# Sync-queue ordering for the table padding and the value reloads in a pre-norm attention plus routed-expert layer

A Trainium2 kernel in raw Bass, reviewed for correctness before it was run.

## The reference

~~~python
import numpy as np
import jax
import jax.numpy as jnp
def _softmax(x, axis=-1):
    return jax.nn.softmax(x, axis=axis)
def _gelu(x):
    return jax.nn.gelu(x, approximate=True)
def _silu(x):
    return jax.nn.silu(x)
def _sigmoid(x):
    return jax.nn.sigmoid(x)
def _layernorm(x, axis=-1, eps=1e-05):
    m = jnp.mean(x, axis=axis, keepdims=True)
    v = jnp.var(x, axis=axis, keepdims=True)
    return (x - m) / jnp.sqrt(v + eps)
def _scatter_add(tgt, idx, src, axis=0):
    return tgt.at[idx].add(src)
def _segment_sum(src, seg, n):
    return jax.ops.segment_sum(src, seg, n)
kernel_name = 'mk_seq_preln_d1_jaxref_r8_7dae99'
def setup_inputs(seed: int=0):
    np.random.seed(seed)
    _w = jnp.asarray
    def _L0_attn_setup():
        import jax, jax.numpy as jnp
        import numpy as np
        import math
        DIM_EMB = 128
        DIM_QK = 128
        DIM_V = 128
        NORM_FACT = 1.0 / math.sqrt(DIM_EMB)
        key = jax.random.key(seed)
        k0, k1, k2, k3 = jax.random.split(key, 4)
        x = jax.random.normal(k0, (4, 512, DIM_EMB), dtype=jnp.float32)
        s = 1.0 / math.sqrt(DIM_EMB)
        Wq = jax.random.uniform(k1, (DIM_QK, DIM_EMB), jnp.float32, -s, s)
        Wk = jax.random.uniform(k2, (DIM_QK, DIM_EMB), jnp.float32, -s, s)
        Wv = jax.random.uniform(k3, (DIM_V, DIM_EMB), jnp.float32, -s, s)
        return {'x': x, 'Wq': Wq, 'Wk': Wk, 'Wv': Wv}
    _L0_attn_in = _L0_attn_setup()
    def _L0_ffn_setup():
        import jax, jax.numpy as jnp
        import numpy as np
        B, S, D, E = (4, 256, 128, 8)
        H = 2 * D
        key = jax.random.key(seed)
        ks = jax.random.split(key, 7)
        s_d = 1.0 / np.sqrt(D)
        s_h = 1.0 / np.sqrt(H)
        return {'x': jax.random.normal(ks[0], (B, S, D), dtype=jnp.float32), 'w_router': jax.random.normal(ks[1], (D, E), dtype=jnp.float32) * s_d, 'b_router': jnp.zeros((E,), dtype=jnp.float32), 'w1': jax.random.normal(ks[2], (E, D, H), dtype=jnp.float32) * s_d, 'b1': jnp.zeros((E, H), dtype=jnp.float32), 'w2': jax.random.normal(ks[3], (E, H, D), dtype=jnp.float32) * s_h, 'b2': jnp.zeros((E, D), dtype=jnp.float32)}
    _L0_ffn_in = _L0_ffn_setup()
    _d = {'L0_attn_x': _L0_attn_in['x'], 'L0_attn_Wq': _L0_attn_in['Wq'], 'L0_attn_Wk': _L0_attn_in['Wk'], 'L0_attn_Wv': _L0_attn_in['Wv'], 'L0_ffn_w_router': _L0_ffn_in['w_router'], 'L0_ffn_b_router': _L0_ffn_in['b_router'], 'L0_ffn_w1': _L0_ffn_in['w1'], 'L0_ffn_b1': _L0_ffn_in['b1'], 'L0_ffn_w2': _L0_ffn_in['w2'], 'L0_ffn_b2': _L0_ffn_in['b2']}
    _x0 = _d['L0_attn_x']
    _d['L0_attn_x'] = jax.random.normal(jax.random.fold_in(jax.random.key(seed), 1), (4, 1024, 128), dtype=_x0.dtype)
    del _x0
    return _d
def reference(L0_attn_x, L0_attn_Wq, L0_attn_Wk, L0_attn_Wv, L0_ffn_w_router, L0_ffn_b_router, L0_ffn_w1, L0_ffn_b1, L0_ffn_w2, L0_ffn_b2):
    def _L0_attn_ref(x, Wq, Wk, Wv):
        import jax, jax.numpy as jnp
        import numpy as np
        import math
        DIM_EMB = 128
        DIM_QK = 128
        DIM_V = 128
        NORM_FACT = 1.0 / math.sqrt(DIM_EMB)
        q = jnp.einsum('bne,de->bnd', x, Wq)
        k = jnp.einsum('bne,de->bnd', x, Wk)
        v = jnp.einsum('bne,de->bnd', x, Wv)
        logits = jnp.einsum('bnd,bmd->bnm', q, k)
        score = jax.nn.softmax(logits, axis=-1) * NORM_FACT
        att = jnp.einsum('bnm,bmv->bnv', score, v)
        return att
    def _L0_ffn_ref(x, w_router, b_router, w1, b1, w2, b2):
        import jax, jax.numpy as jnp
        import numpy as np
        B, S, D, E = (4, 256, 128, 8)
        H = 2 * D
        scores = jax.nn.softmax(x @ w_router + b_router, axis=2)
        expert_probs = jnp.max(scores, axis=2)
        expert_idx = jnp.argmax(scores, axis=2)
        h = jax.nn.relu(jnp.einsum('bsd,edh->ebsh', x, w1) + b1[:, None, None, :])
        y = jnp.einsum('ebsh,ehd->ebsd', h, w2) + b2[:, None, None, :]
        onehot = jax.nn.one_hot(expert_idx, E, dtype=x.dtype)
        out = jnp.einsum('ebsd,bse->bsd', y, onehot)
        return out * expert_probs[..., None]
    x = L0_attn_x
    x = x + _L0_attn_ref(_layernorm(x, axis=-1), L0_attn_Wq, L0_attn_Wk, L0_attn_Wv)
    x = x + _L0_ffn_ref(_layernorm(x, axis=-1), L0_ffn_w_router, L0_ffn_b_router, L0_ffn_w1, L0_ffn_b1, L0_ffn_w2, L0_ffn_b2)
    return x
_drawn_inputs = setup_inputs
def setup_inputs(seed=0):
    import zlib
    import numpy as np
    out = dict(_drawn_inputs(seed))
    spreads = {'L0_ffn_b_router': (0.0, 0.1), 'L0_ffn_b1': (0.0, 0.305), 'L0_ffn_b2': (0.0, 0.1)}
    factors = {}
    for name, (base, spread) in spreads.items():
        noise = np.random.default_rng([zlib.crc32(name.encode()), seed]).standard_normal(out[name].shape)
        drawn = base * np.exp(spread * noise) if base else spread * noise
        out[name] = jnp.asarray(drawn.astype(out[name].dtype))
    for name, factor in factors.items():
        out[name] = (out[name] * factor).astype(out[name].dtype)
    return out
~~~

## The kernel before

This version deadlocked:

~~~text
DeadlockException: Deadlock detected!
simulate(): machine quiescent with 26 timeline(s) still parked — deadlock:
  core 0 I-1160: parked on SemWait { wait: SyncWait { sync_type: semaphore, id: 121, ant_name: Some("xT_hi"), wait_mode: sem_ge_imm, wait_value: Some(3), wait_reg: None }, receive_overhead_ns: 7 }
  core 0 I-1162: parked on DeviceAcquire { device: Engine { engine: DVE, component: WAIT_STAGE }, role: OTHER, parts: DeviceParts { mask: 65535, mode: 0 } }
  core 0 I-1164: parked on DeviceAcquire { device: Engine { engine: DVE, component: WAIT_STAGE }, role: OTHER, parts: DeviceParts { mask: 65535, mode: 0 } }
  core 0 I-1166: parked on DeviceAcquire { device: Engine { engine: DVE, component: WAIT_STAGE }, role: OTHER, parts: DeviceParts { mask: 65535, mode: 0 } }
  core 0 I-1168: parked on DeviceAcquire { device: Engine { engine: DVE, component: WAIT_STAGE }, role: OTHER, parts: DeviceParts { mask: 65535, mode: 0 } }
  core 0 I-1170: parked on DeviceAcquire { device: Engine { engine: DVE, component: WAIT_STAGE }, role: OTHER, parts: DeviceParts { mask: 65535, mode: 0 } }
  core 0 I-1172: parked on DeviceAcquire { device: Engine { engine: DVE, component: WAIT_STAGE }, role: OTHER, parts: DeviceParts { mask: 65535, mode: 0 } }
  core 0 I-1174: parked on DeviceAcquire { device: Engine { engine: DVE, component: WAIT_STAGE }, role: OTHER, parts: DeviceParts { mask: 65535, mode: 0 } }
[cut]
~~~

Parts that the change does not touch are left out, as marked.

~~~python
from contextlib import ExitStack
import concourse.bass as bass
from concourse import mybir
F32 = mybir.dt.float32
F32R = mybir.dt.float32r
BF16 = mybir.dt.bfloat16
I32 = mybir.dt.int32
ACT = mybir.ActivationFunctionType
ALU = mybir.AluOpType
AX = mybir.AxisListType
P = 128
EPS = 1e-5
ROUTE_STEPS = 27
def build_layer(nc, x, Wq, Wk, Wv, w_router, b_router, w1, b1, w2, b2, out):
    B, N, D = x.shape
    E, _, H = w1.shape
    T = 4
    G = T * P
    GROUPS = B * N // G
    PER_BATCH = N // G
    KC = N // P
    HC = H // P
    NORM = float(D) ** -0.5
    BLOCKS = (B * N - E) // P + E
    ROW = 2 * D + 4
    C_PROB, C_TOKEN, C_EXPERT = 2 * D, 2 * D + 1, 2 * D + 2
    NO_TOKEN = 1 << 20
    RING = 4
    BLOCKS_PEELED = RING - 1
# ... lines 30 to 34 left out
    table = nc.dram_tensor("expert_rows", (BLOCKS * P, ROW), F32, kind="Internal").ap()
    table_blocks = table.rearrange("(n p) c -> n p c", p=P)
    with ExitStack() as ctx:
        def sb(name, shape, dt=F32):
            return ctx.enter_context(nc.sbuf_tensor(name, shape, dt))
        def sem(name):
            return ctx.enter_context(nc.semaphore(name))
        x_all = sb("x_all", [P, GROUPS * T, D])
        keysT = sb("keysT", [P, 2, B * N], F32R)
        rows_hl = sb("rows_hl", [P, 2, GROUPS * T, D], F32R)
        values = sb("values", [P, 2, KC, D], F32R)
        probs = sb("probs", [P, 2 * T * N])
        qT = sb("qT", [P, 2, 2, G], F32R)
        probsT = sb("probsT", [P, 2, 2, G], F32R)
        xn = sb("xn", [P, 2, T, D])
        mixedT = sb("mixedT", [P, 2, G])
        pay = sb("pay", [P, 2, T, ROW])
        pay_i = pay[:, :, :, :].bitcast(I32)
        xn2T = sb("xn2T", [P, G])
        w1_sb = sb("w1_sb", [P, E, H])
        w2_sb = sb("w2_sb", [P, E, HC, D])
        b1_rep = sb("b1_rep", [P, E, H])
        b2_rep = sb("b2_rep", [P, E, D])
        wq_sb = sb("wq_sb", [P, D])
        wk_sb = sb("wk_sb", [P, D])
        wv_sb = sb("wv_sb", [P, D])
        wvT = sb("wvT", [P, D])
        m_hl = sb("m_hl", [P, 2, D], F32R)
        wr_sb = sb("wr_sb", [P, E])
        br_rep = sb("br_rep", [P, E])
        ident = sb("ident", [P, P])
        before_f = sb("before_f", [P, P])
        before = sb("before", [P, P], BF16)
        ones = sb("ones", [P, P], BF16)
        descend = sb("descend", [P, E])
        steps128 = sb("steps128", [P, T, E])
        tokens = sb("tokens", [P, GROUPS * T], I32)
        pad_rows = sb("pad_rows", [P, ROW])
        row_sum = sb("row_sum", [P, 2, T])
        weight = sb("weight", [P, 2, T])
        neg_max = sb("neg_max", [P, 2, T])
        stats1 = sb("stats1", [P, T, 6])
        mv1 = sb("mv1", [P, T, 2])
        rstd1 = sb("rstd1", [P, T])
        shift1 = sb("shift1", [P, T])
        stats2 = sb("stats2", [P, T, 6])
        mv2 = sb("mv2", [P, T, 2])
        newton = sb("newton", [P, 3, T])
        minus_half = sb("minus_half", [P, T])
        rstd2 = sb("rstd2", [P, T])
        shift2 = sb("shift2", [P, T])
        logit = sb("logit", [P, T, E])
        logit_max = sb("logit_max", [P, T])
        below = sb("below", [P, T, E])
        rank_key = sb("rank_key", [P, T, E])
        best_key = sb("best_key", [P, T])
        exps = sb("exps", [P, T, E])
        exp_sum = sb("exp_sum", [P, T])
        chosen = sb("chosen", [P, 2, T, E])
        chosen_b = sb("chosen_b", [P, T, E], BF16)
        counts = sb("counts", [P, T + 1, E])
        cap = sb("cap", [P, E])
        nxt = sb("nxt", [P, E])
        need = sb("need", [P, E])
        over = sb("over", [P, T, E])
        over2 = sb("over2", [P, 2, E])
        scan = sb("scan", [P, 4, 2 * E])
        fresh = sb("fresh", [P, E])
        delta = sb("delta", [P, E])
        moved = sb("moved", [P, E])
        room = sb("room", [P, E])
        place = sb("place", [P, T, E])
        place4 = sb("place4", [P, T, 4])
        place2 = sb("place2", [P, T, 2])
        place1 = sb("place1", [P, T])
        position = sb("position", [P, 2, T], I32)
        def probs_tile(parity, j):
            at = (parity * T + j) * N
            return probs[:, at:at + N]
        at = [0]
        def carve(n):
            at[0] += n
            return probs[:, at[0] - n:at[0]]
        block_in = [carve(ROW) for _ in range(RING)]
        block_T = [carve(P) for _ in range(2)]
        hidden = [carve(H) for _ in range(2)]
        hiddenT = [carve(H) for _ in range(2)]
        block_y = [carve(D) for _ in range(2)]
        block_out = [carve(D) for _ in range(RING)]
        ps_s = [ctx.enter_context(nc.psum_tensor(f"ps_s{n}", [P, N], F32)) for n in range(2)]
        ps_t = [ctx.enter_context(nc.psum_tensor(f"ps_t{n}", [P, G], F32)) for n in range(2)]
        ps_u = ctx.enter_context(nc.psum_tensor("ps_u", [P, G], F32))
        ps_m = ctx.enter_context(nc.psum_tensor("ps_m", [P, G], F32))
        x_in = [sem(f"x_in{n}") for n in range(3)]
        qk_in = sem("qk_in")
        v_in = sem("v_in")
        router_in = sem("router_in")
        experts_in = sem("experts_in")
        consts = sem("consts")
        passed = sem("passed")
        pads_ready = sem("pads_ready")
        table_padded = sem("table_padded")
        ident_ready = sem("ident_ready")
        m_psum = sem("m_psum")
        m_hi = sem("m_hi")
        m_lo = sem("m_lo")
        wvT_psum = sem("wvT_psum")
        wvT_ready = sem("wvT_ready")
        ln1 = sem("ln1")
        scale1 = sem("scale1")
        xn_ready = sem("xn_ready")
        xT_psum = sem("xT_psum")
        xT_hi = sem("xT_hi")
        xT_lo = sem("xT_lo")
        q_psum = sem("q_psum")
        q_hi = sem("q_hi")
        q_lo = sem("q_lo")
        rows_hi = sem("rows_hi")
        rows_lo = sem("rows_lo")
        values_in = [sem(f"values_in{n}") for n in range(2)]
        s_psum = sem("s_psum")
        max_ready = sem("max_ready")
        exp_ready = sem("exp_ready")
        weight_ready = sem("weight_ready")
        pT_psum = sem("pT_psum")
        pT_hi = sem("pT_hi")
        pT_lo = sem("pT_lo")
        mixed = sem("mixed")
        mixedT_ready = sem("mixedT_ready")
        att_psum = sem("att_psum")
        x1_ready = sem("x1_ready")
        ln2 = sem("ln2")
        xn2_ready = sem("xn2_ready")
        xn2T_psum = sem("xn2T_psum")
        xn2T_ready = sem("xn2T_ready")
        logit_psum = sem("logit_psum")
        pick = sem("pick")
        exps_ready = sem("exps_ready")
        prob_ready = sem("prob_ready")
        chosen_ready = sem("chosen_ready")
        counts_psum = sem("counts_psum")
        counts_ready = sem("counts_ready")
        numbered = sem("numbered")
        route = sem("route")
        rows_out = [sem(f"rows_out{n}") for n in range(2)]
        b_in = [sem(f"b_in{n}") for n in range(RING)]
        b_x_psum = sem("b_x_psum")
        b_xT = sem("b_xT")
        b_up = sem("b_up")
        b_hidden = sem("b_hidden")
        b_t_psum = sem("b_t_psum")
        b_relu = sem("b_relu")
        b_down = sem("b_down")
        b_biased = sem("b_biased")
        b_done = sem("b_done")
        b_out = [sem(f"b_out{n}") for n in range(RING)]
        def wait(eng, s, value):
            if not isinstance(value, int) or value > 0:
                eng.wait_ge(s, value)
        def apart(eng):
            eng.sem_inc(passed, 1)
        def parts(s, b):
            found = [2 * b + s + d for d in (0, -1, -2, 2)]
            return [v if not isinstance(v, int) or 0 <= v < GROUPS else None for v in found]
        LAST = GROUPS + 2
        LOOP_FROM, LOOP_TO = 1, (GROUPS - 2) // 2
        def pipeline(eng, step):
            for i in range(2 * LOOP_FROM):
                step(i % 2, i // 2)
            with eng.Fori(LOOP_FROM, LOOP_TO) as b:
                for s in range(2):
                    step(s, b)
            for i in range(2 * LOOP_TO, LAST):
                step(i % 2, i // 2)
        LN1_STEPS = 2 * T
        LN2_STEPS = 2 * T + 13
        PICK_STEPS = 6
        CONSTS = 5 + E + T + 1 + 3 + 1
        ps_in = lambda a: (ps_u, ps_m)[a % 2][:, 0:P]
        ps_up = lambda a: ps_s[a % 2][:, 0:H]
        ps_hidden = lambda a: ps_s[a % 2][:, G:G + H]
        ps_down = lambda a: ps_t[a % 2][:, 0:D]
        def number(a, n):
            return a + RING * n
        def uses(a, n):
            return a // RING + n
        def load_expert(eng, a):
            cell = block_in[a % RING][0:1, C_EXPERT:C_EXPERT + 1].bitcast(I32)
            return eng.value_load(cell, min_val=0, max_val=E - 1)
        def blocks(eng, step):
            for a in range(BLOCKS_PEELED):
                step(a, 0)
            with eng.Fori(0, (BLOCKS - BLOCKS_PEELED) // RING) as n:
                for a in range(BLOCKS_PEELED, BLOCKS_PEELED + RING):
                    step(a, n)
        block = ctx.enter_context(nc.Block())
        @block.sync
        def _(sp):
            sp.dma_start(x_all[:, 0:T, :], x_tiles[:, 0:T, :]).then_inc(x_in[0], 16)
            sp.dma_start(wq_sb[:, :], Wq).then_inc(qk_in, 16)
            sp.dma_start(wk_sb[:, :], Wk).then_inc(qk_in, 16)
            sp.dma_start(x_all[:, T:2 * T, :], x_tiles[:, T:2 * T, :]).then_inc(x_in[1], 16)
            sp.dma_start(wv_sb[:, :], Wv).then_inc(v_in, 16)
            sp.dma_start(wr_sb[:, :], w_router).then_inc(router_in, 16)
            sp.dma_start(br_rep[:, :], b_router.partition_broadcast(P)).then_inc(router_in, 16)
            sp.dma_start(x_all[:, 2 * T:, :], x_tiles[:, 2 * T:, :]).then_inc(x_in[2], 16)
            sp.wait_ge(pads_ready, 3)
            sp.dma_start(table.rearrange("(n p) c -> p n c", p=P),
                         pad_rows[:, :].unsqueeze(1).to_broadcast([P, BLOCKS, ROW])).then_inc(table_padded, 16)
            def load_values(b):
                for h in range(2):
                    sp.wait_ge(rows_lo, 2 * b + h + 1)
                    wait(sp, mixed, KC * (2 * b - 1) + T * h + T)
                    apart(sp)
                    sp.dma_start(values[:, :, T * h:T * h + T, :].bitcast(F32),
                                 rows_hl[:, :, bass.ds(b * KC + T * h, T), :].bitcast(F32)).then_inc(values_in[h], 16)
            load_values(0)
            sp.dma_start(w1_sb[:, :, :], w1.rearrange("e d h -> d e h")).then_inc(experts_in, 16)
            for c in range(HC):
                sp.dma_start(w2_sb[:, :, c, :], w2[:, c * P:(c + 1) * P, :].rearrange("e p d -> p e d"))\
                  .then_inc(experts_in, 16)
            sp.dma_start(b1_rep[:, :, :], b1.partition_broadcast(P)).then_inc(experts_in, 16)
            sp.dma_start(b2_rep[:, :, :], b2.partition_broadcast(P)).then_inc(experts_in, 16)
            with sp.Fori(1, B) as b:
                load_values(b)
            for n in range(2):
                sp.wait_ge(rows_out[n], 16 * T * GROUPS // 2)
            sp.wait_ge(pT_psum, KC * GROUPS)
            def load_block(a, n):
                wait(sp, b_out[a % RING], 16 * uses(a, n))
                apart(sp)
                rows = table_blocks[bass.ds(number(a, n), 1), :, :].rearrange("n p c -> p (n c)")
                sp.dma_start(block_in[a % RING], rows).then_inc(b_in[a % RING], 16)
            blocks(sp, load_block)
            for n in range(RING):
                sp.wait_ge(b_out[n], 16 * len(range(n, BLOCKS, RING)))
        @block.gpsimd
        def _(pool):
            pool.memset(ident[:, :], 0.0).then_inc(ident_ready, 1)
            pool.wait_ge(ident_ready, 1)
            pool.affine_select(out=ident[:, :], in_=ident[:, :], compare_op=ALU.not_equal, fill=1.0,
                               base=0, pattern=[[-1, P]], channel_multiplier=1).then_inc(ident_ready, 1)
            pool.memset(pad_rows[:, :], 0.0).then_inc(pads_ready, 1)
            pool.wait_ge(pads_ready, 1)
            pool.memset(pad_rows[:, C_TOKEN:C_TOKEN + 1].bitcast(I32), NO_TOKEN).then_inc(pads_ready, 1)
            pool.memset(before_f[:, :], 1.0).then_inc(consts, 1)
            pool.wait_ge(consts, 1)
            pool.affine_select(out=before_f[:, :], in_=before_f[:, :], compare_op=ALU.is_gt, fill=0.0,
                               base=0, pattern=[[1, P]], channel_multiplier=-1).then_inc(consts, 1)
            pool.wait_ge(consts, 2)
            pool.tensor_copy(before[:, :], before_f[:, :]).then_inc(consts, 1)
            pool.memset(ones[:, :], 1.0).then_inc(consts, 1)
            pool.memset(minus_half[:, :], -0.5).then_inc(consts, 1)
            for e in range(E):
                pool.memset(descend[:, e:e + 1], float(E - e)).then_inc(consts, 1)
            for j in range(T):
                pool.memset(steps128[:, j, :], float(P * j)).then_inc(consts, 1)
            pool.iota(tokens[:, :], pattern=[[P, GROUPS * T]], base=0, channel_multiplier=1).then_inc(consts, 1)
            for state in (cap, nxt, scan):
                pool.memset(state[:], 0.0).then_inc(consts, 1)
            pool.memset(pay[:, :, :, ROW - 1:ROW], 0.0).then_inc(consts, 1)
            pool.wait_ge(consts, CONSTS)
            def scale_rows(k):
                pool.wait_ge(ln1, LN1_STEPS * k + LN1_STEPS)
                wait(pool, xn_ready, T * k)
                apart(pool)
                pool.tensor_scalar(rstd1[:, :], mv1[:, :, 1], EPS, None, ALU.add).then_inc(scale1, 1)
                pool.wait_ge(scale1, 4 * k + 1)
                pool.tensor_tensor(rstd1[:, :], rstd1[:, :], minus_half[:, :], ALU.pow).then_inc(scale1, 1)
                pool.wait_ge(scale1, 4 * k + 2)
                pool.tensor_tensor(shift1[:, :], mv1[:, :, 0], rstd1[:, :], ALU.mult).then_inc(scale1, 1)
                pool.wait_ge(scale1, 4 * k + 3)
                apart(pool)
                pool.tensor_scalar(shift1[:, :], shift1[:, :], -1.0, None, ALU.mult).then_inc(scale1, 1)
            def split_rows(k, s):
                pool.wait_ge(rows_hi, k + 1)
                tiles = bass.ds(k * T, T)
                pool.tensor_tensor(rows_hl[:, 1, tiles, :], xn[:, s, :, :],
                                   rows_hl[:, 0, tiles, :].bitcast(F32), ALU.subtract).then_inc(rows_lo, 1)
            def number_rows(r, s, b):
                wait(pool, rows_out[s], (b - 1) * 16 * T)
                apart(pool)
                pool.tensor_copy(pay_i[:, s, :, C_TOKEN], tokens[:, bass.ds(r * T, T)]).then_inc(numbered, 1)
                pool.wait_ge(pick, PICK_STEPS * r + 5)
                apart(pool)
                pool.tensor_scalar(pay_i[:, s, :, C_EXPERT], best_key[:, :], -1.0, float(E),
                                   ALU.mult, ALU.add).then_inc(numbered, 1)
            def place_rows(r, s):
                done = [0]
                def then(ins, alone=False):
                    done[0] += 1
                    ins.then_inc(route, 1)
                    pool.wait_ge(route, r * ROUTE_STEPS + done[0])
                    if alone:
                        apart(pool)
                over_tiles = lambda v: v.unsqueeze(1).to_broadcast([P, T, E])
                tt = pool.tensor_tensor
                total = counts[:, T, :]
                ranks = counts[:, 0:T, :]
                pool.wait_ge(counts_ready, r + 1)
                pool.wait_ge(pick, PICK_STEPS * r + 6)
                then(tt(need[:, :], total, cap[:, :], ALU.subtract))
                then(tt(over[:, :, :], over_tiles(need[:, :]), steps128[:, :, :], ALU.subtract), alone=True)
                then(pool.tensor_scalar(over[:, :, :], over[:, :, :], 0.0, None, ALU.is_gt))
                then(tt(over2[:, :, :], over[:, 0:2, :], over[:, 2:4, :], ALU.add))
                then(tt(scan[:, 0, E:2 * E], over2[:, 0, :], over2[:, 1, :], ALU.add))
                for n in range(3):
                    then(tt(scan[:, n + 1, E - 1:2 * E], scan[:, n, E - 1:2 * E],
                            scan[:, n, E - 1 - (1 << n):2 * E - (1 << n)], ALU.add), alone=True)
                then(pool.tensor_scalar(fresh[:, :], scan[:, 3, E - 1:2 * E - 1], float(P), None, ALU.mult))
                then(tt(fresh[:, :], fresh[:, :], cap[:, :], ALU.subtract))
                then(tt(delta[:, :], fresh[:, :], nxt[:, :], ALU.subtract))
                then(tt(place[:, :, :], ranks, over_tiles(cap[:, :]), ALU.subtract), alone=True)
                then(pool.tensor_scalar(place[:, :, :], place[:, :, :], 0.0, None, ALU.is_ge))
                then(tt(place[:, :, :], place[:, :, :], over_tiles(delta[:, :]), ALU.mult))
                then(tt(place[:, :, :], place[:, :, :], ranks, ALU.add))
                then(tt(place[:, :, :], place[:, :, :], over_tiles(nxt[:, :]), ALU.add))
                then(tt(place[:, :, :], place[:, :, :], chosen[:, s, :, :], ALU.mult))
                then(tt(place4[:, :, :], place[:, :, 0:4], place[:, :, 4:8], ALU.add))
                then(tt(place2[:, :, :], place4[:, :, 0:2], place4[:, :, 2:4], ALU.add))
                then(tt(place1[:, :], place2[:, :, 0], place2[:, :, 1], ALU.add), alone=True)
                then(pool.tensor_copy(position[:, s, :], place1[:, :]))
                then(tt(moved[:, :], over[:, 0, :], delta[:, :], ALU.mult))
                then(tt(nxt[:, :], nxt[:, :], moved[:, :], ALU.add))
                then(tt(nxt[:, :], nxt[:, :], total, ALU.add), alone=True)
                then(pool.tensor_scalar(room[:, :], scan[:, 0, E:2 * E], float(P), None, ALU.mult))
                then(tt(cap[:, :], room[:, :], need[:, :], ALU.subtract))
                then(tt(scan[:, 0, E - 1:E], scan[:, 0, E - 1:E], scan[:, 3, 2 * E - 1:2 * E], ALU.add))
                assert done[0] == ROUTE_STEPS
                pool.wait_ge(numbered, 2 * r + 2)
                pool.wait_ge(xn2_ready, T * r + T)
                pool.wait_ge(x1_ready, T * r + T)
                pool.wait_ge(prob_ready, 2 * r + 2)
                apart(pool)
                for j in range(T):
                    pool.indirect_dma_start(
                        out=table[:, :], out_offset=bass.IndirectOffsetOnAxis(ap=position[:, s, j:j + 1], axis=0),
                        in_=pay[:, s, j, :], in_offset=None,
                        bounds_check=BLOCKS * P - 1, oob_is_err=False).then_inc(rows_out[s], 16)
            for k in range(2):
                scale_rows(k)
            for k in range(2):
                split_rows(k, k)
            pool.wait_ge(table_padded, 16)
            def step(s, b):
                g, p, r, k = parts(s, b)
                if k is not None:
                    scale_rows(k)
                if r is not None:
                    number_rows(r, s, b)
                if k is not None:
                    split_rows(k, s)
                if r is not None:
                    place_rows(r, s)
            pipeline(pool, step)
            def scatter_block(a, n):
                pool.wait_ge(b_done, number(a, n) + 1)
                apart(pool)
                pool.indirect_dma_start(
                    out=out_rows, in_=block_out[a % RING], in_offset=None,
                    out_offset=bass.IndirectOffsetOnAxis(
                        ap=block_in[a % RING][:, C_TOKEN:C_TOKEN + 1].bitcast(I32), axis=0),
                    bounds_check=B * N - 1, oob_is_err=False).then_inc(b_out[a % RING], 16)
            blocks(pool, scatter_block)
        @block.vector
        def _(dve):
            tt = dve.tensor_tensor
            def stats(src, bn, mv, count, base, part):
                if part in (0, None):
                    for j in range(T):
                        dve.bn_stats(out=bn[:, j, :], in_=src(j)).then_inc(count, 1)
                if part in (1, None):
                    for j in range(T):
                        dve.wait_ge(count, base + j + 1)
                        apart(dve)
                        dve.bn_aggr(out=mv[:, j, :], in_=bn[:, j, :]).then_inc(count, 1)
            def stats1_of(k, s, part=None):
                if part in (0, None):
                    if isinstance(k, int) and k < 2:
                        dve.wait_ge(x_in[k], 16)
                    else:
                        dve.wait_ge(x_in[2], 16)
                    wait(dve, scale1, 4 * k)
                stats(lambda j: x_all[:, bass.ds(k * T + j, 1), :].rearrange("p a d -> p (a d)"),
                      stats1, mv1, ln1, LN1_STEPS * k, part)
            def xT_lo_of(k):
                dve.wait_ge(xT_hi, k + 1)
                cols = bass.ds(k * G, G)
                tt(keysT[:, 1, cols], ps_m[:, :], keysT[:, 0, cols].bitcast(F32), ALU.subtract).then_inc(xT_lo, 1)
            def q_lo_of(k, s):
                dve.wait_ge(q_hi, k + 1)
                tt(qT[:, s, 1, :], ps_m[:, :], qT[:, s, 0, :].bitcast(F32), ALU.subtract).then_inc(q_lo, 1)
            stats1_of(0, 0)
            dve.wait_ge(m_hi, 1)
            tt(m_hl[:, 1, :], ps_t[0][:, 0:D], m_hl[:, 0, :].bitcast(F32), ALU.subtract).then_inc(m_lo, 1)
            xT_lo_of(0)
            stats1_of(1, 1)
            q_lo_of(0, 0)
            xT_lo_of(1)
            q_lo_of(1, 1)
            dve.wait_ge(router_in, 32)
            dve.wait_ge(consts, CONSTS)
            def step(s, b):
                g, p, r, k = parts(s, b)
                q = 1 - s
                def row_max(j):
                    if g is None:
                        return
                    dve.wait_ge(s_psum, T * g + j + 1)
                    wait(dve, exp_ready, T * (g - 2) + j + 1)
                    dve.tensor_reduce(out=neg_max[:, s, j:j + 1], in_=ps_s[j % 2][:, :], axis=AX.X,
                                      op=ALU.max, negate=True).then_inc(max_ready, 1)
                def lo(c):
# ... lines 448 to 581 left out
            def block_step(a, n):
                dve.wait_ge(b_in[a % RING], 16 * (uses(a, n) + 1))
                apart(dve)
                hidden_of(a, n, load_expert(dve, a))
                if a > 0:
# ... lines 587 to 703 left out
        def _(pe):
            HI_LO = ((0, 0), (0, 1), (1, 0))
# ... lines 706 to 881 left out
_INS = ['L0_attn_x', 'L0_attn_Wq', 'L0_attn_Wk', 'L0_attn_Wv', 'L0_ffn_w_router', 'L0_ffn_b_router',
        'L0_ffn_w1', 'L0_ffn_b1', 'L0_ffn_w2', 'L0_ffn_b2']
def kernel(**inputs):
# ... lines 885 to 890 left out
    for name in _INS:
        a = _np.ascontiguousarray(inputs[name])
        arrays[f"in_{name}"] = a
        args.append(nc.dram_tensor(f"in_{name}", a.shape, _mybir.dt.from_np(a.dtype), kind="ExternalInput").ap())
    shape = inputs['L0_attn_x'].shape
    out = nc.dram_tensor("out", shape, _mybir.dt.from_np(_np.dtype("float32")), kind="ExternalOutput").ap()
# ... lines 897 to 900 left out
~~~

## The change

The layer runs attention in a software pipeline over eight groups of 512 tokens. It then scatters each token's row into a table sorted by expert, and runs the expert network block by block from that table. This edit makes the sync queue's wait for the padding row match the two memsets that build it, so the table is pre-filled early and the Pool engine can enter its pipeline. It also puts a separating `apart(sp)` between the two waits that guard each reload of `values`.

~~~diff
--- before.py
+++ after.py
@@ -237,14 +237,15 @@
             sp.dma_start(wv_sb[:, :], Wv).then_inc(v_in, 16)
             sp.dma_start(wr_sb[:, :], w_router).then_inc(router_in, 16)
             sp.dma_start(br_rep[:, :], b_router.partition_broadcast(P)).then_inc(router_in, 16)
             sp.dma_start(x_all[:, 2 * T:, :], x_tiles[:, 2 * T:, :]).then_inc(x_in[2], 16)
-            sp.wait_ge(pads_ready, 3)
+            sp.wait_ge(pads_ready, 2)
             sp.dma_start(table.rearrange("(n p) c -> p n c", p=P),
                          pad_rows[:, :].unsqueeze(1).to_broadcast([P, BLOCKS, ROW])).then_inc(table_padded, 16)
             def load_values(b):
                 for h in range(2):
                     sp.wait_ge(rows_lo, 2 * b + h + 1)
+                    apart(sp)
                     wait(sp, mixed, KC * (2 * b - 1) + T * h + T)
                     apart(sp)
                     sp.dma_start(values[:, :, T * h:T * h + T, :].bitcast(F32),
                                  rows_hl[:, :, bass.ds(b * KC + T * h, T), :].bitcast(F32)).then_inc(values_in[h], 16)
~~~

## The check

The check is the build for the chip, then a run in the instruction-level simulator with its race detector on. The run must end, and the outputs must be finite and agree with the reference within bounds. The ways it can end:

A. it passes
B. a data race: two accesses to the same memory (SBUF, PSUM or DRAM) that nothing orders, a PSUM bank conflict among them
C. a semaphore race: a wait that different increments can meet, or an increment or clear that is not ordered with a wait and can change what the wait sees
D. deadlock or hang: instructions wait on each other for ever, whether the build finds the cycle, the simulator stops, or the run times out
E. NaN or inf turns up in an output or on the way
F. wrong values: finite, but they differ from the reference by more than the check allows
G. a read of memory that was never written or still holds another tile's data, or an access out of bounds
H. the build refuses the kernel: no space, an operand or instruction that the hardware rules do not allow, or a check of the builder such as low-precision accumulation
I. the chip stops the program with an error

## The review, before the run

**Cause of the earlier stop.** `pads_ready` has two increments in the whole visible program. They are the memset of `pad_rows` and the memset of its `C_TOKEN` column. The old `sp.wait_ge(pads_ready, 3)` could never pass, so `table_padded` stayed at 0 and Pool parked at `pool.wait_ge(table_padded, 16)` just before `pipeline(pool, step)`. `scale_rows(2)` lies behind that wait, so group 2 is never normalised and `xT_hi` stops at 2. The dump shows exactly that: `xT_hi`, wait value 3.

**New wait.** Value 2 means both memsets are complete, because the second is issued after `pool.wait_ge(pads_ready, 1)`. The padding DMA therefore reads a finished row, and no third memset is missing. Column `C_EXPERT` of a pad row is integer 0, a legal expert. `NO_TOKEN` is out of bounds for the final scatter, which drops the row through `bounds_check` with `oob_is_err=False`.

**Table in DRAM.** The padding DMA comes first, and Pool waits for `table_padded` before any scatter. The sync queue reads blocks only after `rows_out[n]` reaches 16·4·8/2 = 256. Four groups per parity with four scatters of 16 each give exactly 256.

**`values` reload.** Chunk h of batch b waits for `rows_lo` at 2b+h+1, which is group 2b+h, the group it copies. It then waits for `mixed` at 8(2b-1)+4h+4. For b=1 that is 12 and 16, the two halves of group 1, if PE counts one per key chunk. For b=0 the value is at most 0 and the wait is skipped. The high half in `rows_hl` is ordered through `rows_hi`, then Pool, then `rows_lo`. Nothing in batch b's wait needs batch b's own values, so no cycle appears.

**The added `apart(sp)`.** It increments `passed`, on which no visible line waits. It neither removes nor weakens a wait.

**Pipeline counts.** GROUPS=8, LAST=10, and the loop runs b=1,2. Index k ends at 7 inside the loop and is None from step 6. `CONSTS` is 22, and the listed Pool instructions make 22. `place_rows` has 27 steps, as `ROUTE_STEPS` says. `ln1` takes 8 per group and `scale1` takes 4, matching their waits.

**Pool read-after-write.** Each routing step waits on its own `route` increment before the next. The Trainium skill's GPSIMD Engine Reference asks for such a wait where another Q7 core wrote the data.

**Routing arithmetic.** The shifts 1, 2, 4 over nine entries leave entry 2E-1 without the carry, so adding it to `scan[:, 0, E-1]` is right. `fresh` uses entries E-1 to 2E-2, the exclusive starts. BLOCKS=39 covers the worst split of 4096 tokens over 8 experts.

**Block phase.** 3 peeled blocks plus 9·4 make 39. Ring uses are 10, 10, 10 and 9, as the final `b_out` waits compute. `block_in` overlays `probs`, and the load waits for `pT_psum` at 64, the last transpose. A slot is loaded again only after its `b_out`, and the scatter that raises it follows `b_done`.

**Shared DMA semaphores.** Four scatters share `rows_out[s]`, but every visible wait asks for the full multiple of 64, and the next set of that parity is issued after such a wait. The Trainium skill's DMA page warns about partial counts from transfers in flight together; full totals avoid that.

**Least trusted.** Most of the vector body and all of the PE and ACT programs are not shown. The stopped run never went past the first pipeline step, so the PSUM hand-overs on `ps_u`, `ps_m` and `ps_t`, the writes of `pay` and the reuse of `counts` and `best_key` in later steps are not exercised by it. A race there is the main remaining risk. Numerically, the high/low splits in the attention part look built for accuracy.

Chances: A 0.63, B 0.12, C 0.05, D 0.07, E 0.01, F 0.06, G 0.02, H 0.03, I 0.01.

Forecast: A

## The result

The version passed the check.

## Why

**The sync queue's gate.** The two printed increments of `pads_ready` are the memset of `pad_rows` and the memset of its `C_TOKEN` column. With `sp.wait_ge(pads_ready, 3)` the sync queue would stop for ever. With 2 it passes once both memsets are complete, because each raises the count by one on completion; `pool.wait_ge(pads_ready, 1)` between them keeps the zero fill from landing on the `C_TOKEN` column late.

**How the old wait reached the Vector queue.**
- In Pool's code order, `scale_rows` and `split_rows` for groups 0 and 1 come first. Then comes `pool.wait_ge(table_padded, 16)`, then `pipeline(pool, step)`.
- In step 0, `parts(0, 0)` gives k = 2, so `scale_rows(2)` lies behind that wait.
- On the sync queue, the padding DMA that raises `table_padded` lies behind the `pads_ready` wait. So Pool waited on the sync queue, which waited for an increment nobody made.
- So `scale_rows(2)` never ran. The stopped run shows a wait for `xT_hi` at 3, the value `xT_lo_of(2)` asks for; the code between `scale1` and `xT_hi` is not printed.

A wait of 1 would have been the opposite slip. The padding DMA could then read `pad_rows` while the `C_TOKEN` memset writes it. A pad row left with token 0 would be scattered onto output row 0 instead of being dropped by `bounds_check`. Not run.

**The place of the padding DMA.** It stands before `with sp.Fori(1, B) as b:`. There, `load_values(1)` needs `rows_lo` at 3, which Pool raises only after `table_padded`. Moving the DMA behind that loop would bring the deadlock back. Not run. `load_values(0)` needs only 1 and 2, which Pool raises before its `table_padded` wait.

**Reloads of `values`.** `sp.wait_ge(rows_lo, 2 * b + h + 1)` orders the copy after the split of group 2b+h; the last wait asks for 8, and eight groups are split. The `mixed` wait is -4 and 0 for b = 0, so it is skipped. It is 12 and 16 for b = 1, and 44 and 48 for b = 3. That matches eight increments a group; the code that raises `mixed` is not printed, but the race detector accepted the order.

**The table.** Pool's scatters come after `table_padded`. Block loads come after `rows_out[n]` reaches 16·4·8/2 = 256, which four groups of four scatters per parity supply exactly. `number_rows` waits for a full multiple of 64 before Pool writes its columns of a `pay` slot again; the code that fills the other columns is not printed.

**Slots over `probs`.** `block_in` overlays the attention probabilities, and `sp.wait_ge(pT_psum, KC * GROUPS)` holds the loads until count 64. Each ring slot is reloaded only after `wait(sp, b_out[a % RING], 16 * uses(a, n))`.

**What stays open.** Two lines were changed together, so the runs do not show whether the added `apart(sp)` was needed. It raises `passed`, on which no printed line waits. The PSUM hand-overs and the numerics of the engine programs that are not printed rest on the pass alone, with no margin given.

## On a chip

The simulator pass does not settle the routing choice on near ties or the softmax accuracy on silicon: the check shows no margin. That the semaphore orders also hold under a chip's real DMA and engine timing rests on the counts in the code; no chip run is shown.

## The review in hindsight

The forecast was right. The deciding step was counting the producers: "`pads_ready` has two increments in the whole visible program", followed by the chain through `table_padded` and `scale_rows(2)` to the wait on `xT_hi` at 3. Checking that 2 means both memsets are finished, rather than merely a value that can be reached, ruled out a race on `pad_rows` in place of the deadlock.

One statement went further than its support. "The stopped run never went past the first pipeline step" was given as fact, though the dump is cut and shows only the Vector queue's wait and the work behind it. That Pool stopped before step 0 follows from the code, and `parts` places group 2 in step 0, so the Vector wait fits the statement; how far the PE and ACT queues had run is not shown.

The review established that `apart(sp)` weakens no wait, but did not ask what it gains between two adjacent waits. The runs do not answer that either.

## What to carry to other kernels

When a deadlock dump names a waiter, follow the chain back through each queue's code order until a wait asks for more increments than its producers make, or the chain closes on itself. Here the wrong constant stood on the sync queue, and the chain from the parked Vector wait ran to it through code that is not printed and then through Pool. When such a constant is lowered, check that the new value still means every producer has finished, and that the gated instruction still comes, on its own queue, before the first wait there that depends on it.
